# A change to a kernel

A Trainium2 kernel in Tile. Each change is traced through the code before it is run; then its result is given, and at the end why.

## The inputs

The reference program's inputs, by name, type and shape:

~~~text
x: float32 [4, 512, 512]
ctx_2048: float32 [4, 512, 512]
mask_BxS2_bk0: bool [4, 512]
L0_attn_q_w: float32 [512, 512]
L0_attn_q_b: float32 [512]
L0_attn_kv_w: float32 [1024, 512]
L0_attn_kv_b: float32 [1024]
L0_attn_o_w: float32 [512, 512]
L0_xattn_gamma: float32 []
L0_ffn_w_gate: float32 [2048, 512]
L0_ffn_w_up: float32 [2048, 512]
L0_ffn_w_down: float32 [512, 2048]
L1_attn_Wqkv: float32 [512, 1536]
L1_attn_bqkv: float32 [1536]
L1_attn_Wo: float32 [512, 512]
L1_attn_bo: float32 [512]
L1_ffn_gate_up_packed: int32 [2816, 64]
L1_ffn_gate_up_scales: float16 [4, 2816]
L1_ffn_down_packed: int32 [512, 176]
L1_ffn_down_scales: float16 [11, 512]
~~~

## The kernel

This version passes the check below. Parts that the changes do not touch are left out, as marked.

~~~python
import math
from contextlib import ExitStack
import numpy as np
import concourse.bass as bass
import concourse.tile as tile
from concourse import mybir
from concourse.masks import make_identity
F32 = mybir.dt.float32
F32R = mybir.dt.float32r
F16 = mybir.dt.float16
BF16 = mybir.dt.bfloat16
I32 = mybir.dt.int32
U8 = mybir.dt.uint8
AF = mybir.ActivationFunctionType
ALU = mybir.AluOpType
AX = mybir.AxisListType
PSUM = bass.MemoryType.PSUM
B, S, D = 4, 512, 512
P = 128
NT = 4
MAGIC = 12582912.0
RSQRT_SEED = float(0x5F3759DF)
O_BUFS, T_BUFS, X_BUFS, W_BUFS = 69, 13, 12, 4
D_NEXT = 7
B_NEXT = 13
F_LOAD = 5
F_SCALED, F_ACT, F_PAIR, F_DOWN = 1, 5, 3, 9
ORDER = "A0 A1 A2 A3 B0 B1 B2 B3 C0 C1 C2 C3 D0 D1 D2 D3 E0 E1 E2 E3 F0 F1 F2 F3"
BESIDE = [("A1", "A3", "C0"), ("A3", "B0", ("B", 0)), ("B0", "B2", "C"), ("C3", "D0", "D"), ("E2", "E2", "F")]
class Pipe:
    def __init__(self):
        self.todo = []
    def later(self, n, fn, *args):
        self.todo.append([n, fn, args])
    def tick(self):
        now, self.todo = self.todo, []
        keep = []
        for e in now:
            e[0] -= 1
            if e[0] > 0:
                keep.append(e)
            else:
                e[1](*e[2])
        self.todo = keep + self.todo
    def drain(self):
        while self.todo:
            self.tick()
            yield
class Net:
    def __init__(self, ctx, tc, args):
        self.tc = tc
        self.nc = tc.nc
        self.a = args
        self.n = 0
        pool = lambda name, **kw: ctx.enter_context(tc.tile_pool(name=name, **kw))
        self.const = pool("const", bufs=1)
        self.op = pool("op", bufs=O_BUFS)
        self.tp = pool("tp", bufs=T_BUFS)
        self.xp = pool("xp", bufs=X_BUFS)
        self.wp_ = pool("wp", bufs=W_BUFS)
        self.small = pool("small", bufs=4)
        self.psum = pool("psum", bufs=8, space=PSUM)
        nc = self.nc
        self.ident = self.c("ident", [P, P])
        make_identity(nc, self.ident)
        self.ident16 = self.c("ident16", [P, P], BF16)
        nc.vector.tensor_copy(self.ident16, self.ident)
        self.ones = self.c("ones", [P, P])
        nc.gpsimd.memset(self.ones, 1.0)
        scratch = lambda name, shape: nc.dram_tensor(name, shape, F32, kind="Internal").ap()
        self.had_scratch = scratch("had_scratch", (2, 2048, 512))
        self.xd = [args["x"]] + [scratch(f"x{i}", (B, S, D)) for i in range(1, 6)] + [args["out"]]
        self.bg = {}
        self.gu, self.dn = {}, []
        self.pre = {}
        self.w1 = {}
        self.mean, self.scale = {}, {}
        self.tern = {name: {} for name in self.TERNARY}
    def uid(self, s):
        self.n += 1
        return f"{s}_{self.n}"
    def sb(self, pool, tag, name, dt, cols):
        return pool.tile([P, 2048 // mybir.dt.size(dt)], dt, tag=tag, name=self.uid(name))[:, :cols]
    def o(self, name, dt=F32, cols=512):
        return self.sb(self.op, "o", name, dt, cols)
    def t(self, name, dt=F32, cols=512):
        return self.sb(self.tp, "t", name, dt, cols)
    def x(self, name):
        return self.sb(self.xp, "x", name, F32, 512)
    def w(self, name, dt=F32):
        return self.sb(self.wp_, "w", name, dt, 512)
    def s(self, tag, cols, bufs=4):
        return self.small.tile([P, cols], F32, tag=tag, bufs=bufs, name=self.uid(tag))
    def c(self, name, shape, dt=F32):
        return self.const.tile(shape, dt, tag=name, name=name)
    def pa(self, name):
        return self.psum.tile([P, 512], F32, tag="p", name=self.uid(name))
    def pb(self, name, dt=F32):
        return self.psum.tile([P, 2048 // mybir.dt.size(dt)], dt, tag="p", name=self.uid(name))
    def split(self, src, name, lo_eng=None, hi_eng=None):
        nc = self.nc
        hi = self.o(name + "h", F32R)
        lo = self.o(name + "l", F32R)
        if hi_eng is None or hi_eng is nc.scalar:
            nc.scalar.copy(hi, src)
        else:
            hi_eng.tensor_copy(hi, src)
        (lo_eng or nc.vector).tensor_tensor(lo, src, hi.bitcast(F32), ALU.subtract)
        return hi, lo
    def mm3(self, out, pairs, start=True):
        nc = self.nc
        n = len(pairs)
        for i, ((lh, ll), (rh, rl)) in enumerate(pairs):
            nc.tensor.matmul(out, lh, rh, start=start and i == 0, stop=False)
            nc.tensor.matmul(out, lh, rl, start=False, stop=False)
            nc.tensor.matmul(out, ll, rh, start=False, stop=i == n - 1)
    @staticmethod
    def cols(pair, c):
        return pair[0][:, c], pair[1][:, c]
    def rsqrt(self, ve, s):
        nc = self.nc
        sh, y, t = s[:, 0:4], s[:, 4:8], s[:, 8:12]
        nc.vector.tensor_scalar(sh.bitcast(I32), ve.bitcast(I32), 1, None, ALU.logical_shift_right)
        nc.vector.tensor_scalar(y.bitcast(I32), sh.bitcast(I32), -1.0, RSQRT_SEED, ALU.mult, ALU.add)
        for _ in range(3):
            nc.vector.tensor_tensor(t, y, y, ALU.mult)
            nc.vector.scalar_tensor_tensor(t, t, -0.5, ve, ALU.mult, ALU.mult)
            nc.vector.scalar_tensor_tensor(y, t, 1.5, y, ALU.add, ALU.mult)
        return y
    def ln_stats(self, y, i, ln):
        nc = self.nc
        nc.vector.bn_stats(ln[:, 8:14], y)
        nc.vector.bn_aggr(ln[:, 2 * i : 2 * i + 2], ln[:, 8:14])
    def ln_tile(self):
        return self.s("ln", 32, 3)
    def ln_rsqrt(self, ln):
        nc = self.nc
        ve = ln[:, 16:20]
        nc.vector.tensor_scalar(ve, ln[:, 0:8].rearrange("p (i two) -> p i two", two=2)[:, :, 1], 1e-5, None, ALU.add)
        self.rsqrt(ve, ln[:, 20:32])
    def finish(self, pipe, ys, ln, phase, b):
        nc = self.nc
        self.ln_rsqrt(ln)
        def norm(i):
            nc.vector.tensor_scalar(ys[i], ys[i], ln[:, 2 * i : 2 * i + 1], ln[:, 24 + i : 25 + i], ALU.subtract, ALU.mult)
        def store(i):
            nc.sync.dma_start(self.xd[phase + 1][b, i * P : (i + 1) * P, :], ys[i])
        for i in range(NT):
            pipe.later(3, norm, i)
            pipe.later(4, store, i)
    def transpose4(self, srcs, j, name):
        pt = self.pb(name)
        for i in range(NT):
            self.nc.tensor.transpose(pt[:, i * P : (i + 1) * P], srcs[i][:, j * P : (j + 1) * P], self.ident)
        return pt
    def load(self, t, ap):
        self.nc.sync.dma_start(t, ap)
        return t
    def load_x(self, phase, b):
        return [self.load(self.x("x"), self.xd[phase][b, i * P : (i + 1) * P, :]) for i in range(NT)]
    def load_pairs(self, pipe, srcs, name, res, lag=3):
        fs = [self.load(self.o(name), ap) for ap in srcs]
        for n, f in enumerate(fs):
            pipe.later(lag + n // 2, lambda f=f: res.append(self.split(f, name, lo_eng=self.nc.gpsimd)))
    def feature_major(self, pipe, x, name, res):
        for k in range(NT):
            pipe.tick()
            pt = self.transpose4(x, k, name)
            pipe.later(1, lambda pt=pt: res.append(self.split(pt, name)))
            yield
# ... lines 171 to 176 left out
        fs = {}
# ... lines 178 to 183 left out
        self.wp = {}
# ... lines 185 to 188 left out
    def l0_attn_wvo(self, pipe):
        nc = self.nc
        self.wvo = []
        ow, vw = [[self.wp[nm, k] for k in range(NT)] for nm in ("ow", "vw")]
        for m in range(NT):
            pipe.tick()
            ps = self.pa("wvo")
            self.mm3(ps, [(self.cols(vw[k], slice(m * P, (m + 1) * P)), ow[k]) for k in range(NT)])
            pipe.later(1, lambda ps=ps: self.wvo.append(self.split(ps, "wvo")))
            yield
# ... lines 199 to 201 left out
        ps = self.pb("bvo")
# ... lines 203 to 212 left out
        self.wp = {}
    def l0_attn(self, b):
        nc, a = self.nc, self.a
        pipe = Pipe()
        xT = self.pre.pop(("xT", b))
        qk = ([], [])
        def evac(ps, w, m):
# ... lines 220 to 223 left out
            nc.sync.dma_start(sw[64:128, :], z[0:64, :])
            def turn():
                nc.vector.tensor_tensor(z, z, self.rope_cos, ALU.mult)
                nc.gpsimd.tensor_tensor(sw, sw, self.rope_sin, ALU.mult)
            def join():
                nc.gpsimd.tensor_tensor(z, z, sw, ALU.add)
                qk[w].append(self.split(z, "qk"))
# ... lines 231 to 258 left out
        def soft(ps, i):
            nc.vector.tensor_reduce(sm[:, i : i + 1], ps, AX.X, ALU.max, negate=True)
            e = self.o("ae")
            nc.scalar.activation(e, ps, AF.Exp, bias=sm[:, i : i + 1], accum_out=sm[:, 4 + i : 5 + i])
            es.append(e)
# ... lines 264 to 279 left out
        def add(ps, i):
            nc.vector.scalar_tensor_tensor(x[i], ps, r[:, i : i + 1], x[i], ALU.mult, ALU.add)
            self.ln_stats(x[i], i, ln)
# ... lines 283 to 294 left out
        pipe = Pipe()
        def pair(f):
            hi, lo = self.t("kh", F32R), self.o("kl", F32R)
            nc.scalar.copy(hi, f)
            nc.gpsimd.tensor_tensor(lo, f, hi.bitcast(F32), ALU.subtract)
            kl.append(lo)
            pipe.later(1, spread, hi)
        def spread(hi):
            for h in range(2):
                k = self.o("kd")
                for o in range(2):
                    nc.sync.dma_start(k[o * 64 : o * 64 + 64, :], hi.bitcast(F32)[h * 64 : h * 64 + 64, :])
                kd.append(k.bitcast(F32R))
# ... lines 308 to 315 left out
    def l0_xattn(self, b):
        nc = self.nc
        pipe = Pipe()
# ... lines 319 to 323 left out
        def stacks(n):
            hi, lo = self.t("qh", F32R), self.t("ql", F32R)
            nc.scalar.activation(hi, x[n], AF.Copy, scale=0.125)
            nc.vector.scalar_tensor_tensor(lo, x[n], 0.125, hi.bitcast(F32), ALU.mult, ALU.subtract)
            us[n] = []
            for h in range(2):
                u = self.o("qu")
                for o in range(2):
                    src = lo if o != h else hi
                    nc.sync.dma_start(u[o * 64 : o * 64 + 64, :], src.bitcast(F32)[h * 64 : h * 64 + 64, :])
                us[n].append(u.bitcast(F32R))
        def soft(ps, sm, h, i, es):
            nc.vector.tensor_reduce(sm[:, h : h + 1], ps, AX.X, ALU.max, negate=True)
            e = self.o("be")
            nc.scalar.activation(e, ps, AF.Exp, bias=sm[:, h : h + 1], accum_out=sm[:, 2 + h : 3 + h])
            es[h].append(e)
        def norm(sm, es, i):
            nc.vector.reciprocal(sm[:, 4:6], sm[:, 2:4])
            for h in range(2):
                nc.gpsimd.tensor_scalar(es[h][i], es[h][i], sm[:, 4 + h : 5 + h], 1.0, ALU.mult, ALU.mult)
        def turn(n, es, j, po):
            pTs = []
            for h in range(2):
                pt = self.transpose4(es[h], j, "bT")
                pT = self.t("bpT")
                (nc.scalar.copy if h == 0 or j % 2 else nc.vector.tensor_copy)(pT, pt)
                pTs.append(pT)
            pipe.later(1, out, n, j, po, pTs)
        def out(n, j, po, pTs):
            if j == 0:
                po.append(self.pb("bo"))
            for h in range(2):
                c = n * P + h * 64
                nc.tensor.matmul(po[0][h * 64 : h * 64 + 64, :], cT[j][:, c : c + 64], pTs[h], start=j == 0, stop=j == NT - 1)
            if j == NT - 1:
                pipe.later(1, add, n, po[0])
        def add(n, ps):
            nc.vector.scalar_tensor_tensor(x[n], ps, self.gamma, x[n], ALU.mult, ALU.add)
            self.ln_stats(x[n], n, ln)
# ... lines 363 to 366 left out
        for n in range(NT):
            u, es, po = us.pop(n), [[], []], []
            for i in range(NT):
                pipe.tick()
                if (n, i) == (0, 2) and b + 1 < B:
                    self.bg["B", b + 1] = self.l0_xattn_ctx(b + 1)
                if b + 1 < B and ("B", b + 1) in self.bg:
                    next(self.bg["B", b + 1], None)
                if i == 0 and n + 2 < NT:
                    stacks(n + 2)
                sm = self.s("bsm", 6, 8)
                for h in range(2):
                    ps = self.pa("bs")
                    c = slice(i * P, (i + 1) * P)
                    q = slice(h * 64, h * 64 + 64)
                    nc.tensor.matmul(ps, u[h][:, c], kd[2 * n + h], start=True, stop=False)
                    nc.tensor.matmul(ps, u[h][q, c], kl[n][q, :], start=False, stop=True)
                    pipe.later(1, soft, ps, sm, h, i, es)
                pipe.later(1, norm, sm, es, i)
                pipe.later(6, turn, n, es, i, po)
                yield "next" if 4 * n + i == B_NEXT else None
        yield from pipe.drain()
        self.finish(pipe, x, ln, 1, b)
        yield from pipe.drain()
    TERNARY = ("wg_t", "wu_t", "wd_t")
    def ternary_chunks(self, name):
        w = self.a[name]
        return [(k, c, w[k * P : (k + 1) * P, c * 512 : (c + 1) * 512]) for c in range(w.shape[1] // 512) for k in range(w.shape[0] // P)]
    def l0_ffn_scales(self):
        nc = self.nc
        self.had = self.c("had", [P, P], F32R)
        self.had16 = self.load(self.c("had16", [P, P]), self.a["had16"])
        f = self.w("had")
        nc.gpsimd.dma_start(f[:, 0:P], self.a["had"])
        pipe = Pipe()
        pipe.later(3, nc.vector.tensor_copy, self.had, f[:, 0:P])
        for name in self.TERNARY:
            chunks = self.ternary_chunks(name)
            part = self.c(name + "_abs", [P, len(chunks)])
            def absum(f, n):
                nc.vector.tensor_reduce(part[:, n : n + 1], f, AX.X, ALU.add, apply_absolute_value=True)
            for n, (k, c, ap) in enumerate(chunks):
                pipe.tick()
                pipe.later(1, absum, self.load(self.w("tw"), ap), n)
                yield
            yield from pipe.drain()
            m = self.c(name + "_mean", [P, 4])
            nc.vector.tensor_reduce(m[:, 2:3], part, AX.X, ALU.add)
            yield
            ps = self.pb("tot")
            nc.tensor.matmul(ps[:, 0:1], self.ones, m[:, 2:3], start=True, stop=True)
            yield
            nc.vector.tensor_scalar(m[:, 0:1], ps[:, 0:1], 1.0 / (len(chunks) * P * 512), 1e-5, ALU.mult, ALU.max)
            nc.vector.reciprocal(m[:, 1:2], m[:, 0:1])
            self.mean[name], self.scale[name] = m[:, 0:1], m[:, 1:2]
    def l0_ffn_weights(self):
        nc = self.nc
        yield from self.bg["C0"]
        pipe = Pipe()
        order = [("wg_t", x) for x in self.ternary_chunks("wg_t")]
        up = [("wu_t", x) for x in self.ternary_chunks("wu_t")]
        order = [e for c in range(4) for e in order[4 * c : 4 * c + 4] + up[4 * c : 4 * c + 4]]
        order += [("wd_t", x) for x in self.ternary_chunks("wd_t")]
        cur = []
        def quant(name, k, c, f):
            nc.vector.tensor_scalar(f, f, self.scale[name], MAGIC, ALU.mult, ALU.add)
            nc.vector.tensor_scalar(f, f, MAGIC + 1.0, MAGIC - 1.0, ALU.min, ALU.max)
            pipe.later(1, put, name, k, c, f)
        def put(name, k, c, f):
            if not cur:
                cur.append(self.o("tb", BF16, 1024))
            o = cur[0][:, 0:512] if len(cur) == 1 else cur[0][:, 512:1024]
            cur.append(o)
            nc.scalar.activation(o, f, AF.Copy, bias=-MAGIC)
            self.tern[name][k, c] = o
            if len(cur) == 3:
                cur.clear()
        for name, (k, c, ap) in order:
            pipe.tick()
            pipe.later(1, quant, name, k, c, self.load(self.w("tw"), ap))
            yield
        yield from pipe.drain()
    def l0_ffn(self, b):
        nc = self.nc
        pipe = Pipe()
        x = self.load_x(2, b)
        self.need("C", lambda: "wd_t" in self.scale)
        yield
        yield
        cm = self.s("cm", 40, 2)
        am, a1, sc, cs, f2 = (cm[:, 4 * n : 4 * n + 4] for n in range(5))
        for i in range(NT):
            nc.vector.tensor_reduce(am[:, i : i + 1], x[i], AX.X, ALU.max, apply_absolute_value=True)
            if i % 2:
                yield
        nc.gpsimd.tensor_scalar(a1, am, 1e-5, 1.0 / 128.0, ALU.max, ALU.mult)
        nc.vector.reciprocal(sc, a1)
        nc.vector.tensor_scalar(cs, a1, self.mean["wu_t"], 1.0 / math.sqrt(2048.0), ALU.mult, ALU.mult)
        dgs = self.t("dg")
        for i in range(NT):
            nc.vector.tensor_scalar(dgs[:, i * P : (i + 1) * P], self.ident, a1[:, i : i + 1], None, ALU.mult)
        qs = []
        for i in range(NT):
            f = self.t("qf")
            nc.vector.tensor_scalar(f, x[i], sc[:, i : i + 1], MAGIC, ALU.mult, ALU.add)
            q = self.t("q", BF16, 512)
            nc.vector.tensor_scalar(q, f, MAGIC, 127.0, ALU.subtract, ALU.min)
            qs.append(q)
            if i % 2:
                yield
        ps = self.pb("arow")
        nc.tensor.matmul(ps, self.ones, dgs, start=True, stop=True)
        arow = self.o("arow")
        nc.scalar.activation(arow, ps, AF.Copy, scale=self.mean["wg_t"])
        yield
        qT = []
        for k in range(0, NT, 2):
            pt = self.pb("qT", BF16)
            for kk in range(2):
                for i in range(NT):
                    nc.tensor.transpose(pt[:, kk * 512 + i * P : kk * 512 + (i + 1) * P], qs[i][:, (k + kk) * P : (k + kk + 1) * P], self.ident16)
            q = self.o("qT", BF16, 1024)
            nc.scalar.copy(q, pt)
            qT += [q[:, 0:512], q[:, 512:1024]]
            yield
        scratch = self.had_scratch[b % 2]
        def gate(o, pg, pu):
            g = self.t("g")
            nc.vector.tensor_tensor(g, pg, arow, ALU.mult)
            nc.scalar.activation(g, g, AF.Silu)
            pipe.later(2, up, o, pu, g)
        def up(o, pu, g):
            nc.vector.tensor_tensor(g, pu, g, ALU.mult)
            hi, lo = self.t("hh", F32R), self.t("hl", F32R)
            nc.scalar.copy(hi, g)
            nc.gpsimd.tensor_tensor(lo, g, hi.bitcast(F32), ALU.subtract)
            pipe.later(2, had, o, hi, lo)
        def had(o, hi, lo):
            ph = self.pb("ph")
            nc.tensor.matmul(ph, self.had, hi, start=True, stop=False)
            nc.tensor.matmul(ph, self.had, lo, start=False, stop=True)
            pipe.later(1, keep, o, ph)
        def keep(o, ph):
            w = self.t("hw")
            nc.scalar.copy(w, ph)
            pipe.later(2, lambda: nc.sync.dma_start(scratch[o * P : (o + 1) * P, :], w))
        tern = self.tern
        for o in range(16):
            pipe.tick()
            c, m = o // 4, slice((o % 4) * P, (o % 4) * P + P)
            self.need("C", lambda: (3, c) in tern["wu_t"])
            pg, pu = self.pa("pg"), self.pa("pu")
            for k in range(NT):
                nc.tensor.matmul(pg, tern["wg_t"][k, c][:, m], qT[k], start=k == 0, stop=k == NT - 1)
            for k in range(NT):
                nc.tensor.matmul(pu, tern["wu_t"][k, c][:, m], qT[k], start=k == 0, stop=k == NT - 1)
            pipe.later(1, gate, o, pg, pu)
            yield "next" if o == 6 else None
        yield from pipe.drain()
        z = [self.load(self.o("z"), scratch.rearrange("(i c b) t -> c i b t", i=16, c=16)[c]) for c in range(16)]
        ln = self.ln_tile()
        yield
        yield
        q2T = {}
        def amax(am, i, g, ps, fs):
            nc.vector.tensor_reduce(am[:, g : g + 1], ps, AX.X, ALU.max, apply_absolute_value=True)
            f = self.o("q2f")
            nc.scalar.copy(f, ps)
            fs.append(f)
        def scales(am, i, fs):
            a2, s2 = am[:, 4:5], am[:, 5:6]
            nc.vector.tensor_reduce(a2, am[:, 0:4], AX.X, ALU.max)
            nc.vector.tensor_scalar(a2, a2, cs[:, i : i + 1], None, ALU.mult)
            nc.vector.tensor_scalar(a2, a2, 1e-5, 1.0 / 128.0, ALU.max, ALU.mult)
            nc.vector.reciprocal(s2, a2)
            nc.vector.tensor_scalar(s2, s2, cs[:, i : i + 1], None, ALU.mult)
            nc.gpsimd.tensor_scalar(f2[:, i : i + 1], a2, self.mean["wd_t"], None, ALU.mult)
            for half in range(2):
                pipe.later(1 + half, quant, i, half, fs, s2)
        def quant(i, half, fs, s2):
            q = self.t("q2", BF16, 1024)
            for g in range(2):
                f = fs[half * 2 + g]
                (nc.gpsimd if half else nc.vector).tensor_scalar(f, f, s2, MAGIC, ALU.mult, ALU.add)
                nc.vector.tensor_scalar(q[:, g * 512 : g * 512 + 512], f, MAGIC, 127.0, ALU.subtract, ALU.min)
            pipe.later(2, turn, i, half, q)
        def turn(i, half, q):
            pt = self.pb("q2T", BF16)
            for c in range(8):
                nc.tensor.transpose(pt[:, c * P : (c + 1) * P], q[:, c * P : (c + 1) * P], self.ident16)
            pipe.later(1, flip, i, half, pt)
        def flip(i, half, pt):
            q = self.o("q2T", BF16, 1024)
            nc.scalar.copy(q, pt)
            q2T[i, half] = q
            if half:
                pipe.later(2, down, i)
        def down(i):
            ps = self.pb("dn")
            for c in range(16):
                nc.tensor.matmul(ps, q2T[i, c // 8][:, (c % 8) * P : (c % 8) * P + P], tern["wd_t"][c, 0], start=c == 0, stop=c == 15)
            pipe.later(1, add, i, ps)
        def add(i, ps):
            nc.vector.scalar_tensor_tensor(x[i], ps, f2[:, i : i + 1], x[i], ALU.mult, ALU.add)
            self.ln_stats(x[i], i, ln)
        self.need("C", lambda: (15, 0) in tern["wd_t"])
        for i in range(NT):
            am2, fs = self.s("am2", 6), []
            for g in range(4):
                pipe.tick()
                ps = self.pb("had2")
                for c in range(4):
                    nc.tensor.matmul(ps[:, c * P : (c + 1) * P], z[g * 4 + c][:, i * P : (i + 1) * P], self.had16, start=True, stop=True)
                pipe.later(1, amax, am2, i, g, ps, fs)
                yield
            pipe.later(2, scales, am2, i, fs)
        yield "next"
        yield from pipe.drain()
        self.finish(pipe, x, ln, 2, b)
        yield from pipe.drain()
    def l1_attn_weights(self):
        nc, a = self.nc, self.a
        b1 = self.load(self.c("b1", [P, 16]), a["bqkv"])
        nc.vector.tensor_scalar(b1[:, 12:16], b1[:, 0:NT], 32.0 ** -0.5, None, ALU.mult)
        self.b1 = b1
        self.thr = self.load(self.c("thr", [P, 8]), a["thr"])
        self.m10k = self.c("m10k", [P, 1])
        nc.gpsimd.memset(self.m10k, -10000.0)
        self.negm = self.c("negm", [P, P], BF16)
        nc.gpsimd.memset(self.negm, -1e30)
        nc.gpsimd.affine_select(self.negm, self.negm, pattern=[[1, P]], compare_op=ALU.is_gt, fill=0.0, base=0, channel_multiplier=-1)
        f = self.w("after")
        nc.gpsimd.memset(f[:, 0:P], 1.0)
        nc.gpsimd.affine_select(f[:, 0:P], f[:, 0:P], pattern=[[-1, P]], compare_op=ALU.is_gt, fill=0.0, base=0, channel_multiplier=1)
        self.after = self.c("after", [P, P], F32R)
        nc.scalar.copy(self.after, f[:, 0:P])
        self.onesr = self.c("onesr", [P, P], F32R)
        nc.vector.tensor_copy(self.onesr, self.ones)
        pipe = Pipe()
        order = [(c, k, a["wqkv"][k * P : (k + 1) * P, c * 512 : (c + 1) * 512]) for c in (0, 1, 2) for k in range(NT)]
        order += [(3, k, a["wo"][k * P : (k + 1) * P, :]) for k in range(NT)]
        def put(c, k, f):
            self.w1[k, c] = self.split(f, "w1", lo_eng=nc.vector)
        for c, k, ap in order:
            pipe.tick()
            pipe.later(1, put, c, k, self.load(self.w("w1"), ap))
            yield
        yield from pipe.drain()
        ps = self.pb("bo1")
        for k in range(NT):
            bvb = self.t("bvb", cols=P)
            nc.vector.tensor_scalar(bvb, self.ones, b1[:, 8 + k : 9 + k], None, ALU.mult)
            bp = self.t("bvp", F32R, 256)
            nc.vector.tensor_copy(bp[:, 0:P], bvb)
            nc.vector.tensor_tensor(bp[:, P:256], bvb, bp.bitcast(F32)[:, 0:P], ALU.subtract)
            for n, (l, r) in enumerate(((0, 0), (0, 1), (1, 0))):
                nc.tensor.matmul(ps, bp[:, l * P : l * P + P], self.w1[k, 3][r], start=k == 0 and n == 0, stop=k == 3 and n == 2)
        self.bo1 = self.load(self.o("bo1"), a["bo"].to_broadcast([P, 512]))
        yield
        yield
        nc.vector.tensor_tensor(self.bo1, ps, self.bo1, ALU.add)
        self.w1["done"] = True
    def l1_attn(self, b):
        nc = self.nc
        pipe = Pipe()
# ... lines 632 to 639 left out
        def project(w, m):
            ps = self.pa("dq")
            self.mm3(ps, [(self.cols(self.w1[k, w], slice(m * P, (m + 1) * P)), xT[k]) for k in range(NT)])
            pipe.later(1, pair, w, m, ps)
        def pair(w, m, ps):
            f = self.t("dqf")
            if w == 0:
                nc.scalar.activation(f, ps, AF.Identity, bias=self.b1[:, 12 + m : 13 + m], scale=32.0 ** -0.5)
            else:
                nc.scalar.activation(f, ps, AF.Identity, bias=self.b1[:, NT + m : NT + m + 1])
            hi, lo = self.t("dqh", F32R), self.t("dql", F32R)
            nc.scalar.copy(hi, f)
            nc.gpsimd.tensor_tensor(lo, f, hi.bitcast(F32), ALU.subtract)
            pipe.later(1, stack, w, m, hi, lo)
        def stack(w, m, hi, lo):
            for h in range(4):
                k3 = self.o("stk")
                for r, src in enumerate((hi, lo, hi) if w == 0 else (hi, hi, lo)):
                    (nc.gpsimd if r == 2 else nc.sync).dma_start(k3[r * 32 : r * 32 + 32, :], src[h * 32 : h * 32 + 32, :].bitcast(F32))
                st[w, m * 4 + h] = k3[0:96, :].bitcast(F32R)
        v, vp = [], []
        def values(ps):
            f, hi, lo = self.o("dv"), self.o("dvh", F32R), self.o("dvl", F32R)
            nc.scalar.copy(f, ps)
            nc.scalar.copy(hi, f)
            nc.vector.tensor_tensor(lo, f, hi.bitcast(F32), ALU.subtract)
            v.append(f)
            vp.append((hi, lo))
        yield from pipe.drain()
        for w in range(2):
            pipe.tick()
            project(w, 0)
            yield
        for i in range(NT):
            pipe.tick()
            ps = self.pa("dv")
            self.mm3(ps, [(self.cols(xT[k], slice(i * P, (i + 1) * P)), self.w1[k, 2]) for k in range(NT)])
# ... lines 677 to 680 left out
        nm, den, em, rd = (dm[:, 64 * n : 64 * n + 64] for n in range(4))
        oT, cur, suf, half = [], [], {}, []
        def later_sum(i):
            ps = self.pb("suf")
            todo = [(self.after, vp[i][0]), (self.after, vp[i][1])]
            for j in range(i + 1, NT):
                todo += [(self.onesr, vp[j][0]), (self.onesr, vp[j][1])]
            for n, (l, r) in enumerate(todo):
                nc.tensor.matmul(ps, l, r, start=n == 0, stop=n == len(todo) - 1)
            pipe.later(1, keep_sum, i, ps)
        def keep_sum(i, ps):
            suf[i] = self.o("suf")
            nc.scalar.copy(suf[i], ps)
        def scores(hh):
            q3, k3 = st.pop((0, hh)), st.pop((1, hh))
            p01, p2, p3 = self.pa("ds"), self.pa("ds"), self.pa("ds")
            place = ((p01, 0), (p01, 256), (p2, 0), (p3, 0))
            for i, (ps, o) in enumerate(place):
                w = o + P * (i + 1)
                nc.tensor.matmul(ps[:, w - P : w], self.ident16, self.negm, start=i != 1, stop=False, skip_group_check=True)
            tiles = []
            for i, (ps, o) in enumerate(place):
                w = max(256, P * (i + 1))
                nc.tensor.matmul(ps[:, o : o + w], q3[:, i * P : (i + 1) * P], k3[:, 0:w], start=False, stop=True, skip_group_check=True)
                tiles.append(ps[:, o : o + P * (i + 1)])
            pipe.later(1, soft, hh, tiles)
        def soft(hh, tiles):
            n4 = nm[:, hh * 4 : hh * 4 + 4]
            e02, e1, e3 = self.t("de"), self.t("de"), self.t("de")
            es = [e02[:, 0:P], e1[:, 0 : 2 * P], e02[:, P:512], e3]
            for i in range(NT):
                ps = tiles[i]
                nc.vector.tensor_reduce(n4[:, i : i + 1], ps, AX.X, ALU.max, negate=True)
                nc.vector.tensor_tensor(n4[:, i : i + 1], n4[:, i : i + 1], self.thr[:, i : i + 1], ALU.min)
                nc.scalar.activation(es[i], ps, AF.Exp, bias=n4[:, i : i + 1], accum_out=den[:, hh * 4 + i : hh * 4 + i + 1])
            pipe.later(1, turn, hh, es)
        def turn(hh, es):
            for n, js in enumerate(((0,), (1, 3), (2,))):
                pt, o = half.pop() if n == 2 and hh % 2 else (self.pb("dT"), 0)
                at = []
                for j in js:
                    for i in range(j, NT):
                        nc.tensor.transpose(pt[:, o + (i - j) * P : o + (i - j + 1) * P], es[i][:, j * P : (j + 1) * P], self.ident)
                    at.append((hh, j, o))
                    o += (NT - j) * P
                if o < 512:
                    half.append((pt, o))
                    continue
                if n == 2:
                    at.append((hh - 1, 2, 0))
                f = self.o("dpT")
                (nc.vector.tensor_copy if n == 1 else nc.scalar.copy)(f, pt)
                for hj, j, o in at:
                    cur.append((j, hj, f[:, o : o + (NT - j) * P]))
            if hh % 4 == 3:
                pipe.later(1, values_out, cur[:])
                cur.clear()
        def values_out(cur):
            po = self.pb("do")
            for j, hj, p in sorted(cur, key=lambda c: c[:2]):
                h = hj % 4
                nc.tensor.matmul(po[h * 32 : h * 32 + 32, j * P :], v[j][:, hj * 32 : hj * 32 + 32], p, start=j == 0, stop=j == NT - 1)
            pipe.later(1, keep_out, po)
        def keep_out(po):
            f = self.o("doT")
            nc.scalar.copy(f, po)
            oT.append(f)
# ... lines 748 to 757 left out
        nc.scalar.activation(em, nm, AF.Exp, bias=self.m10k)
# ... lines 759 to 764 left out
        wide = lambda t, i: by_tile(t)[:, i, :].unsqueeze(2).to_broadcast([P, 16, 32])
        def merge(i, pt):
            o = self.o("do")
            nc.vector.tensor_tensor(o, pt, suf[i], ALU.add)
            nc.vector.tensor_tensor(hv(o), hv(o), wide(rd, i), ALU.mult)
            os.append(o)
# ... lines 771 to 782 left out
        def add(ps, i):
            nc.vector.tensor_tensor(x[i], ps, x[i], ALU.add)
            self.ln_stats(x[i], i, ln)
# ... lines 786 to 794 left out
    def l1_xattn_weights(self):
        nc = self.nc
        self.row0 = self.c("row0", [P, P], BF16)
        nc.gpsimd.memset(self.row0, 0.0)
        nc.gpsimd.memset(self.row0[0:1, :], 1.0)
    def l1_xattn(self, b):
        nc, a = self.nc, self.a
        pipe = Pipe()
# ... lines 803 to 813 left out
        pen = self.t("pen", BF16, 512)
        nc.vector.tensor_scalar(pen, mk, 1.0, 1e30, ALU.subtract, ALU.mult)
        nc.vector.tensor_reduce(valid, mk, AX.X, ALU.max)
        yield from self.feature_major(pipe, x, "ex", xT)
        yield from pipe.drain()
        self.load_pairs(pipe, rows("ctx"), "ecn", cn)
        es = []
        scale = 512.0 ** -0.5
        def soft(ps, i):
            nc.vector.tensor_reduce(em[:, i : i + 1], ps, AX.X, ALU.max, negate=True)
            nc.vector.tensor_scalar(em[:, i : i + 1], em[:, i : i + 1], scale, None, ALU.mult)
            e = self.o("ee")
            nc.scalar.activation(e, ps, AF.Exp, bias=em[:, i : i + 1], scale=scale, accum_out=em[:, 4 + i : 5 + i])
            es.append(e)
        for i in range(NT):
            pipe.tick()
            ps = self.pa("es")
            nc.tensor.matmul(ps, self.row0, pen, start=True, stop=False)
            self.mm3(ps, [(self.cols(xT[k], slice(i * P, (i + 1) * P)), cT[k]) for k in range(NT)], start=False)
            pipe.later(3, soft, ps, i)
            yield
        yield "next"
        yield from pipe.drain()
        nc.vector.reciprocal(em[:, 8:12], em[:, 4:8])
        nc.vector.tensor_scalar(em[:, 8:12], em[:, 8:12], valid, None, ALU.mult)
        pT = []
        yield from self.feature_major(pipe, es, "ep", pT)
        yield from pipe.drain()
        yield from self.value_rows(pipe, pT, cn, x, em[:, 8:12], 4, b)
    def l1_ffn_weights(self):
        nc, a = self.nc, self.a
        pipe = Pipe()
# ... lines 846 to 850 left out
        def bits(w):
            nc.vector.tensor_scalar(w, w, sh4, c6, ALU.logical_shift_left, ALU.arith_shift_right)
            nc.vector.tensor_scalar(w, w, msk4, None, ALU.bitwise_and)
            return w.bitcast(F32)
        def codes(i, u, w):
            self.gu[i, u] = self.o("gu", F32R)
            nc.vector.tensor_scalar(self.gu[i, u], bits(w), 2.0 ** 126, None, ALU.mult)
        def down(w, sc):
            f = bits(w)
            nc.vector.scalar_tensor_tensor(f, f, 2.0 ** 126, sc, ALU.mult, ALU.mult)
            self.dn.append(self.split(f, "p4", lo_eng=nc.gpsimd))
        for i in range(11):
            for u in range(2):
                pipe.tick()
                pipe.later(F_LOAD, codes, i, u, self.load(self.w("p4", I32), a["gu_p"][i, u]))
                yield
            pipe.tick()
            sc = self.load(self.t("p4s", F16), a["dn_s"][i : i + 1, :].to_broadcast([P, 512]))
            pipe.later(F_LOAD, down, self.load(self.w("p4", I32), a["dn_p"][i]), sc)
            yield
        yield from pipe.drain()
    def l1_ffn(self, b):
        nc = self.nc
        pipe = Pipe()
# ... lines 875 to 878 left out
        yield from self.feature_major(pipe, x, "fx", xT)
        yield from pipe.drain()
        acc, y, hs = [], {}, {}
        def scaled(i, u, g, ps):
            s = self.gs[:, (i * 2 + u) * 4 + g : (i * 2 + u) * 4 + g + 1]
            if g == 0:
                y[u] = self.t("fg")
                nc.scalar.activation(y[u], ps, AF.Copy, scale=s)
            elif g == 3 and u == 0:
                y2 = self.t("fg2")
                nc.scalar.activation(y2, ps, AF.Copy, scale=s)
                y[u, 2] = y2
            else:
                nc.vector.scalar_tensor_tensor(y[u], ps, s, y[u], ALU.mult, ALU.add)
            if g == 3:
                o = y.pop(u)
                if (u, 2) in y:
                    nc.gpsimd.tensor_tensor(o, o, y.pop((u, 2)), ALU.add)
                pipe.later(F_ACT, *((up, i, o) if u else (gate, o)))
        def gate(o):
            nc.scalar.activation(o, o, AF.Silu)
            y["gate"] = o
        def up(i, o):
            nc.vector.tensor_tensor(o, o, y.pop("gate"), ALU.mult)
            pipe.later(F_PAIR, pair, i, o)
        def pair(i, o):
            hi, lo = self.t("fhh", F32R), self.t("fhl", F32R)
            nc.scalar.copy(hi, o)
            nc.gpsimd.tensor_tensor(lo, o, hi.bitcast(F32), ALU.subtract)
            for t in range(NT):
                pipe.later(F_DOWN + 2 * t, down, i, t, (hi, lo))
        def down(i, t, h):
            if len(acc) <= t:
                acc.append(self.pb("facc"))
            c = slice(t * P, (t + 1) * P)
            for n, (l, r) in enumerate(((0, 0), (0, 1), (1, 0))):
                nc.tensor.matmul(acc[t], h[l][:, c], self.dn[i][r], start=i == 0 and n == 0, stop=i == 10 and n == 2)
        for i in range(11):
            self.need("F", lambda: len(self.dn) > min(10, i + 1))
            for u in range(2):
                for g in range(4):
                    pipe.tick()
                    ps = self.pa("fg")
                    for n in range(2):
                        nc.tensor.matmul(ps, self.gu[i, u][:, g * P : (g + 1) * P], xT[g][n], start=n == 0, stop=n == 1)
                    pipe.later(F_SCALED, scaled, i, u, g, ps)
                    yield
        yield "next"
        x = self.load_x(5, b)
        yield from pipe.drain()
        fm = self.s("fm", 24, 2)
        ss, ve = fm[:, 0:4], fm[:, 4:8]
        for i in range(NT):
            sq = self.t("fsq")
            nc.scalar.activation(sq, acc[i], AF.Square, accum_out=ss[:, i : i + 1])
            if i % 2:
                yield
        nc.vector.tensor_scalar(ve, ss, 1.0 / 512.0, 1e-6, ALU.mult, ALU.add)
        r = self.rsqrt(ve, fm[:, 8:20])
        ln = self.ln_tile()
        for i in range(NT):
            nc.vector.scalar_tensor_tensor(x[i], acc[i], r[:, i : i + 1], x[i], ALU.mult, ALU.add)
            self.ln_stats(x[i], i, ln)
            if i % 2:
                yield
        self.finish(pipe, x, ln, 5, b)
        yield from pipe.drain()
    def need(self, key, ready):
        while not ready():
            if next(self.bg[key], "end") == "end":
                assert ready(), key
def lanes(order, task, step):
    todo = [(e.strip("+!"), e[0] == "+", max(1, e.count("!"))) for e in order]
    plain = [name for name, _, _ in todo]
    live, done = {}, set()
    n, said = 0, 9
    while todo or live:
        if todo and len(live) < 2:
            name, soon, times = todo[0]
            before = chr(ord(name[0]) - 1) + name[1]
            if (before in done or before not in plain) and (said >= times or not live or soon):
                todo.pop(0)
                live[name] = task(name)
                last = name
                n, said = n + 1, 0
        for name, g in list(live.items()):
            word = next(g, "end")
            if word == "end":
                live.pop(name)
                done.add(name)
            elif word == "next" and name == last:
                said += 1
        step(n)
def body(tc, args, phases=range(6)):
    with ExitStack() as ctx:
        net = Net(ctx, tc, args)
        net.gamma = net.load(net.c("gamma", [P, 1]), args["gamma"].to_broadcast([P, 1]))
        if 0 in phases:
            net.l0_attn_weights()
        net.l1_xattn_weights()
        net.bg = {("B", 0): net.l0_xattn_ctx(0), "C0": net.l0_ffn_scales(), "C": net.l0_ffn_weights(), "D": net.l1_attn_weights(), "F": net.l1_ffn_weights()}
        f = [net.l0_attn, net.l0_xattn, net.l0_ffn, net.l1_attn, net.l1_xattn, net.l1_ffn]
        plain = ORDER.replace("+", "").replace("!", "").split()
        order = ORDER.split() if len(phases) == 6 else ["ABCDEF"[p] + str(b) for p in phases for b in range(B)]
        def step(n):
            if len(phases) == 6:
                for first, last, key in BESIDE:
                    if plain.index(first) < n <= plain.index(last) + 1:
                        next(net.bg[key], None)
        def start(name):
            return f["ABCDEF".index(name[0])](int(name[1]))
        lanes(order, start, step)
def layout(inp):
    f = {k: np.asarray(v) for k, v in inp.items()}
    d = {}
    half = 64
    inv = (np.float32(1.0) / np.float32(10000.0) ** (np.arange(half, dtype=np.float32) / np.float32(half))).astype(np.float32)
    fr = np.arange(S, dtype=np.float32)[:, None] * inv[None, :]
    cos, sin = np.cos(fr).astype(np.float32).T, np.sin(fr).astype(np.float32).T
    c2, s2 = np.concatenate([cos, cos], 0), np.concatenate([-sin, sin], 0)
    d["rope_cos"], d["rope_sin"] = c2, s2
    d["x"] = f["x"]
    d["x_t"] = f["x"].transpose(0, 2, 1)
# ... lines 1002 to 1010 left out
    d["wu_t"] = f["L0_ffn_w_up"].T
    d["wd_t"] = f["L0_ffn_w_down"].T.reshape(16, 16, 8, 512).transpose(1, 0, 2, 3).reshape(2048, 512)
    h2 = np.array([[1, 1], [1, -1]], np.float32)
    h16 = np.kron(np.kron(h2, h2), np.kron(h2, h2))
    d["had"] = np.kron(h16, np.kron(h2, np.kron(h2, h2)))
    d["had16"] = np.kron(h16, np.eye(8, dtype=np.float32))
    d["wqkv"] = f["L1_attn_Wqkv"]
    d["bqkv"] = np.concatenate([f["L1_attn_bqkv"].reshape(12, P).T, np.zeros((P, 4), np.float32)], 1)
# ... lines 1019 to 1034 left out
def kernel(**inputs):
    import concourse.bacc as _bacc
    from concourse.bass_utils import run_bass_kernel_spmd as _run
    nc = _bacc.Bacc("TRN2", target_bir_lowering=False, num_devices=1)
    arrays = layout(inputs)
    args = {k: nc.dram_tensor(f"in_{k}", v.shape, mybir.dt.from_np(v.dtype), kind="ExternalInput").ap() for k, v in arrays.items()}
    args["out"] = nc.dram_tensor("out_0_dram", (B, S, D), F32, kind="ExternalOutput").ap()
    with tile.TileContext(nc) as tc:
        body(tc, args)
    r = _run(nc, [{f"in_{k}": v for k, v in arrays.items()}], core_ids=[0])
    return r.results[0]["out_0_dram"]
~~~

## The check

Each version is built for the chip and then run in the instruction-level simulator with its race detector on. The run must end, and the outputs must be finite and agree with the reference within bounds. A version can fail by a data race, a semaphore race, a deadlock, NaN or inf, wrong values, a read of memory that it has not written, or a refusal by the build. The simulator fills memory that was never written with NaN and refuses most reads of bytes that still belong to an earlier tile. Tile gives a tile its slot at its first write; tiles of one tag take their slots in the order in which the code first writes them, while other ready work may be reordered; a deadlock over slots is found when the kernel is built.

## Change 1, to the kernel above

~~~diff
--- before.py
+++ after.py
@@ -21,6 +21,7 @@
 MAGIC = 12582912.0
 RSQRT_SEED = float(0x5F3759DF)
 O_BUFS, T_BUFS, X_BUFS, W_BUFS = 69, 13, 12, 4
+C_NEXT = 9
 D_NEXT = 7
 B_NEXT = 13
 F_LOAD = 5
@@ -521,66 +522,80 @@
             for k in range(NT):
                 nc.tensor.matmul(pu, tern["wu_t"][k, c][:, m], qT[k], start=k == 0, stop=k == NT - 1)
             pipe.later(1, gate, o, pg, pu)
-            yield "next" if o == 6 else None
+            yield "next" if o == C_NEXT else None
         yield from pipe.drain()
         z = [self.load(self.o("z"), scratch.rearrange("(i c b) t -> c i b t", i=16, c=16)[c]) for c in range(16)]
         ln = self.ln_tile()
         yield
         yield
-        q2T = {}
-        def amax(am, i, g, ps, fs):
-            nc.vector.tensor_reduce(am[:, g : g + 1], ps, AX.X, ALU.max, apply_absolute_value=True)
+        yield
+        acc = self.t("amx")
+        fs, q2T = [], {}
+        def amax(c, ps):
+            if c == 0:
+                nc.vector.tensor_scalar(acc, ps, 0.0, None, ALU.abs_max)
+            else:
+                nc.vector.scalar_tensor_tensor(acc, ps, 0.0, acc, ALU.abs_max, ALU.max)
             f = self.o("q2f")
             nc.scalar.copy(f, ps)
             fs.append(f)
-        def scales(am, i, fs):
-            a2, s2 = am[:, 4:5], am[:, 5:6]
-            nc.vector.tensor_reduce(a2, am[:, 0:4], AX.X, ALU.max)
-            nc.vector.tensor_scalar(a2, a2, cs[:, i : i + 1], None, ALU.mult)
-            nc.vector.tensor_scalar(a2, a2, 1e-5, 1.0 / 128.0, ALU.max, ALU.mult)
-            nc.vector.reciprocal(s2, a2)
-            nc.vector.tensor_scalar(s2, s2, cs[:, i : i + 1], None, ALU.mult)
-            nc.gpsimd.tensor_scalar(f2[:, i : i + 1], a2, self.mean["wd_t"], None, ALU.mult)
-            for half in range(2):
-                pipe.later(1 + half, quant, i, half, fs, s2)
-        def quant(i, half, fs, s2):
-            q = self.t("q2", BF16, 1024)
-            for g in range(2):
-                f = fs[half * 2 + g]
-                (nc.gpsimd if half else nc.vector).tensor_scalar(f, f, s2, MAGIC, ALU.mult, ALU.add)
-                nc.vector.tensor_scalar(q[:, g * 512 : g * 512 + 512], f, MAGIC, 127.0, ALU.subtract, ALU.min)
-            pipe.later(2, turn, i, half, q)
-        def turn(i, half, q):
-            pt = self.pb("q2T", BF16)
-            for c in range(8):
-                nc.tensor.transpose(pt[:, c * P : (c + 1) * P], q[:, c * P : (c + 1) * P], self.ident16)
-            pipe.later(1, flip, i, half, pt)
-        def flip(i, half, pt):
-            q = self.o("q2T", BF16, 1024)
-            nc.scalar.copy(q, pt)
-            q2T[i, half] = q
-            if half:
-                pipe.later(2, down, i)
-        def down(i):
-            ps = self.pb("dn")
-            for c in range(16):
-                nc.tensor.matmul(ps, q2T[i, c // 8][:, (c % 8) * P : (c % 8) * P + P], tern["wd_t"][c, 0], start=c == 0, stop=c == 15)
-            pipe.later(1, add, i, ps)
+        for c in range(16):
+            if c % 2 == 0:
+                pipe.tick()
+            ps = self.pb("had2")
+            nc.tensor.matmul(ps, self.had16, z[c], start=True, stop=True)
+            pipe.later(1, amax, c, ps)
+            if c % 2:
+                yield
+        yield from pipe.drain()
+        pt = self.pb("amT")
+        for i in range(NT):
+            nc.tensor.transpose(pt[:, i * P : (i + 1) * P], acc[:, i * P : (i + 1) * P], self.ident)
+        am2 = self.s("am2", 8, 2)
+        a2, s2 = am2[:, 0:4], am2[:, 4:8]
+        nc.vector.tensor_reduce(a2, pt.rearrange("p (i f) -> p i f", i=NT), AX.X, ALU.max)
+        nc.vector.tensor_tensor(a2, a2, cs, ALU.mult)
+        nc.vector.tensor_scalar(a2, a2, 1e-5, 1.0 / 128.0, ALU.max, ALU.mult)
+        nc.vector.reciprocal(s2, a2)
+        nc.vector.tensor_tensor(s2, s2, cs, ALU.mult)
+        nc.gpsimd.tensor_scalar(f2, a2, self.mean["wd_t"], None, ALU.mult)
+        dg = self.t("dg")
+        for i in range(NT):
+            nc.vector.tensor_scalar(dg[:, i * P : (i + 1) * P], self.ident, s2[:, i : i + 1], None, ALU.mult)
+        yield
+        ps = self.pb("srow")
+        nc.tensor.matmul(ps, self.ones, dg, start=True, stop=True)
+        srow = self.t("srow")
+        nc.scalar.copy(srow, ps)
+        yield
+        def quant(c):
+            f = fs[c]
+            (nc.vector if c % 4 == 3 else nc.gpsimd).tensor_tensor(f, f, srow, ALU.mult)
+            pipe.later(1, rounds, c, f)
+        def rounds(c, f):
+            nc.vector.tensor_scalar(f, f, 127.0, MAGIC, ALU.min, ALU.add)
+            if c % 2 == 0:
+                q2T[c // 2] = self.o("q2T", BF16, 1024)
+            nc.scalar.activation(q2T[c // 2][:, (c % 2) * 512 : (c % 2) * 512 + 512], f, AF.Copy, bias=-MAGIC)
+        for c in range(16):
+            if c % 4 == 0:
+                pipe.tick()
+            quant(c)
+            if c % 4 == 3:
+                yield
+        yield from pipe.drain()
         def add(i, ps):
             nc.vector.scalar_tensor_tensor(x[i], ps, f2[:, i : i + 1], x[i], ALU.mult, ALU.add)
             self.ln_stats(x[i], i, ln)
         self.need("C", lambda: (15, 0) in tern["wd_t"])
         for i in range(NT):
-            am2, fs = self.s("am2", 6), []
-            for g in range(4):
-                pipe.tick()
-                ps = self.pb("had2")
-                for c in range(4):
-                    nc.tensor.matmul(ps[:, c * P : (c + 1) * P], z[g * 4 + c][:, i * P : (i + 1) * P], self.had16, start=True, stop=True)
-                pipe.later(1, amax, am2, i, g, ps, fs)
-                yield
-            pipe.later(2, scales, am2, i, fs)
-        yield "next"
+            pipe.tick()
+            ps = self.pb("dn")
+            for c in range(16):
+                o = (c % 2) * 512 + i * P
+                nc.tensor.matmul(ps, q2T[c // 2][:, o : o + P], tern["wd_t"][c, 0], start=c == 0, stop=c == 15)
+            pipe.later(1, add, i, ps)
+            yield
         yield from pipe.drain()
         self.finish(pipe, x, ln, 2, b)
         yield from pipe.drain()
@@ -953,7 +968,7 @@
     live, done = {}, set()
     n, said = 0, 9
     while todo or live:
-        if todo and len(live) < 2:
+        if todo and len(live) < (3 if todo[0][0][0] in "CD" else 2):
             name, soon, times = todo[0]
             before = chr(ord(name[0]) - 1) + name[1]
             if (before in done or before not in plain) and (said >= times or not live or soon):
~~~

### Trace

1. The hunks, in order.
 - New constant `C_NEXT = 9`.
 - `l0_ffn`: "next" moves from `o == 6` to `o == 9`; one more `yield` after the z loads.
 - The second Hadamard becomes `matmul(ps, self.had16, z[c])`, 16 PSUM tiles of tag "p", with a running maximum in `acc` (tag "t") and 16 `q2f` tiles (tag "o").
 - New `pt` "amT" (p), `am2` with 8 columns and 2 bufs, `dg` (t), `srow` (p and t), 8 `q2T` tiles (o, BF16 1024); `quant`/`rounds` replace the token-major quantisation and the BF16 transposes.
 - The down matmuls read `q2T[c // 2]` at column `(c % 2) * 512 + i * P`; the closing `yield "next"` is gone.
 - `lanes`: the limit of live tasks is 3 when the next task is a C or a D, otherwise 2.

2. Layout of the new Hadamard. Before, `ps[token, j] = sum_p z[c][p, token] * had16[p, j]`. Now `ps[j, token] = sum_p had16[p, j] * z[c][p, token]`, which is the transpose of the same block. The output is 512 fp32 columns, exactly one bank. The old down matmul used the transposed block of chunk c with `tern["wd_t"][c, 0]`; the new one takes chunk c, tokens `i * P` onward. c = 0, i = 0 gives columns 0..127 of `q2T[0]`; c = 7, i = 2 gives 768..895 of `q2T[3]`; c = 15, i = 3 gives 896..1023 of `q2T[7]`. The widths fit 1024, and the values match.

3. Maximum. c = 0 writes `acc` as |ps|; c = 1..15 take the max of |ps| and `acc`, with one PSUM input each, which the PSUM page's limit on VectorE allows. `acc[j, token]` is then transposed per 128 tokens, so `pt[token, i*128 + j]`, and the reduce over f gives `a2[token, i]`. `cs` is [P, 4] in the same layout. This agrees with the old `scales`. `acc` is complete: c = 14 and 15 are handled in the drain's tick before `pt`.

4. Row of scales. `dg` block i is ident times `s2[:, i]`; ones times `dg` puts `s2[token]` on every partition. `f * srow`, min 127, plus MAGIC, then minus MAGIC: clamping at 127 before rounding gives the same integer as rounding and then clamping. GpSimd reads `f` and `srow`, both in SBUF. No numeric fault here.

5. Are the `q2T` tiles written before they are read? `rounds` for even c creates the tile and odd c fills the other half, in list order of the pipe; the drain finishes c = 12..15. All 1024 columns are written. Closed by `yield from pipe.drain()` ahead of `add`.

6. Next, the third lane. Which small tags are sized for two tasks? `cm = self.s("cm", 40, 2)` has two slots and lives from the first amax reduce to the last `add`, which reads `f2[:, i : i + 1]`, a slice of `cm`. `ln` has 3 bufs and the x pool 12, that is 4 per task. Can three C tasks be live together?

7. Count the calls of one C task (call k ends at its k-th yield):
 - 1, 2: the first yields. 3, 4: `cm` first written, reduces into `am`. 5, 6: a1, `dgs` (t), qf and q (t). 7: `arow` (p, o). 8, 9: qT.
 - 10 + o for o = 0..15, so "next" (o = 9) is call 19 and o = 15 is call 25.
 - Drain: the last o needs ticks 1, 3, 5, 6, 8, hence calls 26..33. Call 34: z loads; 35, 36: yields.
 - 37..44: the 16 had2 matmuls, two per call; 45: drain; 46: `amT`, `am2`, `dg`; 47: `srow`; 48..51: quant; 52: drain; 53..56: dn; 57: last add; 58..61: finish.
 `need` advances a background generator without yielding, so it does not change these counts.

8. Launch times, with call k of C0 at time k. C0 says "next" at time 19. At the top of the next trip `said >= times` holds, B1 is done since B3 has been launched under a limit of two live tasks, and at most C0 and B3 are live if B2 has ended. If B2 still lingered, C1 could be delayed. The tail of B2 after "next" is 2 trips plus two short drains, and B3 has run 14 score trips plus 19 trips of C0 in that time, so B2 has ended. C1 call k is at time 19 + k.

9. C1 says "next" at time 38. At time 39 the head of the list is C2, before is "B2", which is done. B3, past its "next" since time 0, has only two trips and its drains left, so it has ended. Live is C0 and C1, and `len(live) < 3` is true. C2 starts, with call k at time 38 + k. C0 does not end until time 62. So three C tasks are live from 39 on.

10. What does C2 ask for? Its `cm` is first written in call 3, time 41: the third tile of a tag with 2 slots. It must wait for the release of C0's `cm`, whose last readers are C0's `add` instructions, traced at times 54..57. The wait alone is legal, provided that C0 can reach those adds without anything of C2.

11. Can it? Tiles of tag "t" are first written in code order. C2's `dgs = self.t("dg")` is traced at call 5, time 43. It reads `a1`, which reads `am` in C2's `cm`, so it cannot run before C0's `cm` is released. C0's own `dg = self.t("dg")` comes in call 46, time 46, after it in the tag's order; `srow` (t) follows at 47. The same holds of tag "p": C2's `arow` PSUM at time 45 reads `dgs` and precedes C0's `amT` at time 46.

12. Close the chain. C0's `amT` and `dg` stand behind C2's blocked tiles; `srow` needs `dg`; `quant` needs `srow`; `rounds` needs `quant`; the dn matmuls need `q2T`; `add` needs dn; the release of C0's `cm` needs `add`; C2's `am`, and with it `dgs`, needs that release. That is a cycle. Could other ready work break it? Reordering does not let a later tile of a tag take its first write ahead of an earlier one. Extra slots in "t" or "p" do not help, since the block is the order and not the count.

13. Does a small error in the counts matter? C2's first t tile would have to come after C0's last needed t, p and o tiles, the latest being the dn PSUM at times 53..56. The gap is about ten trips, more than any plausible miscount. In the version before, the limit of 2 meant that C2 started only after C0 had ended, so two `cm` slots sufficed.

14. Remaining places. `had_scratch[b % 2]`: C2's first stores into half 0 come about time 55, while C0's z loads are at time 34; this is ordered by tracking if at all, and is not reached. `am2` with 2 bufs is short-lived. `had16` is loaded in plain fp32 and matched with fp32 z, legal as before.

15. Weighing: arithmetic, layouts and operands hold. The third live C task against two `cm` slots makes a slot cycle on every schedule, found while the kernel is built. The residual doubt is whether `abs_max` or some builder check refuses earlier. The forecast is a deadlock.

Verdict before the run: it deadlocks (chance of passing: 5 in 100).

### Result

The version deadlocked.

~~~text
DeadlockException: Deadlock detected!
Tile after_1842_7012 (needed by I-7013, InstMemset from kernel.py::614) is waiting for a slot of tag 'w' of pool 'wp' (bufs=4); all of that tag's slots are held by tw_1120_4477, tw_1705_6509, tw_1707_6515, tw_1708_6520.
Tile cm_1605_6141 (needed by I-6142, InstTensorReduce from kernel.py::460) is waiting for a slot of tag 'cm' of pool 'small' (bufs=2); all of that tag's slots are held by cm_1323_5185, cm_1437_5616.
Tile x_1838_6994 (needed by I-6995, InstDMACopy from kernel.py::158) is waiting for a slot of tag 'x' of pool 'xp' (bufs=12); all of that tag's slots are held by x_1303_5116, x_1304_5118, x_1305_5120, x_1306_5122, x_1419_5560, x_1420_5562, x_1421_5564, x_1422_5566, x_1579_6065, x_1580_6067, x_1581_6069, x_1582_6071.
If the tiles on a line above must be live at the same time, raise bufs= for their tag or give some of them another tag.
  line 1057, in kernel: with tile.TileContext(nc) as tc:
~~~

## Trying a fix

Steps 9 to 12 found it: cm_1605_6141 is C2's, and the two slots of tag cm are held by C0's cm_1323_5185 and C1's cm_1437_5616. C3's x_1838_6994 waits behind them. The widened lane limit is the fault; a third cm slot would leave pool op overbooked by an early D0.

~~~diff
--- before.py
+++ after.py
@@ -969,5 +969,5 @@
     n, said = 0, 9
     while todo or live:
-        if todo and len(live) < (3 if todo[0][0][0] in "CD" else 2):
+        if todo and len(live) < 2:
             name, soon, times = todo[0]
             before = chr(ord(name[0]) - 1) + name[1]
~~~

C2 now starts only after C0 has ended, so two cm slots suffice, and D0 starts near call 43 of C3, when its 16 z tiles have mostly become q2f tiles. The new risk is tag o: 32 w1 tiles beside the ternary tiles, C2's 16 and C3's 3 count to about 69 of 69 at the worst trip. Tag t is also near 13 where two C tasks overlap. Both counts look just sufficient, though D0's left-out lines leave doubt. Chance of passing: 77 in 100.

The patched version was refused by the build.

~~~text
DOES NOT COMPILE: (TensorScalarPtr: I-5997)Source Kernel "kernel:"File "kernel.py",line 536 [INTERNAL_ERROR] [NCC_IXCG864] ISA check failed
 6# 0x0000564B01D3959B in bin/walrus_driver
[cut]
~~~

### A second try, on top of the first

The first try removed the slot deadlock: the kernel now gets through scheduling, and a refusal that it hid shows. The back end's ISA check NCC_IXCG864 rejects I-5997, a TensorScalarPtr from line 536; the message is cut after its stack. Counted from the hunk header, line 536 is the change's `nc.vector.tensor_scalar(acc, ps, 0.0, None, ALU.abs_max)`. Printed calls of that form with a missing second operation use other operations, so `abs_max` is the likely cause. The same operation stands two lines below in `scalar_tensor_tensor`, and is replaced too. A repair must keep the running maximum of magnitudes without `abs_max`: `max(acc, f, -f)` gives it. Reading the SBUF copy `f` allows both inputs at c = 0, where two PSUM inputs would be wrong.

~~~diff
--- before.py
+++ after.py
@@ -533,10 +533,9 @@
         fs, q2T = [], {}
         def amax(c, ps):
-            if c == 0:
-                nc.vector.tensor_scalar(acc, ps, 0.0, None, ALU.abs_max)
-            else:
-                nc.vector.scalar_tensor_tensor(acc, ps, 0.0, acc, ALU.abs_max, ALU.max)
             f = self.o("q2f")
             nc.scalar.copy(f, ps)
+            if c:
+                nc.vector.tensor_tensor(acc, f, acc, ALU.max)
+            nc.vector.scalar_tensor_tensor(acc, f, -1.0, f if c == 0 else acc, ALU.mult, ALU.max)
             fs.append(f)
         for c in range(16):
~~~

At c = 0 `acc` becomes max(-f, f), and each later block folds in f and then -f, so the values equal the intended absolute maximum exactly. All inputs lie in SBUF and start at partition 0, and no tile is added. The remaining risks are the ISA's acceptance of `mult` with `max`, which no printed `scalar_tensor_tensor` uses, and faults that only the simulator would show, since the build stopped before the run. Both seem small. Chance of passing: 86 in 100.

The patched version passed the check.

The run confirms that both faults are gone and the values pass; the patched version was not run on a chip. The lane line cures the cycle but probably adds more order than needed: it gives up the third lane for C and D alike. `cm = self.s("cm", 40, 3)` would be another place for the C tasks. That this "would leave pool op overbooked by an early D0" is a guess resting on left-out lines of `l1_attn`, and no run tested it.

## Why change 1 failed

The rule that decides the deadlock is in the check's text: tiles of one tag are first written in code order. A blocked tile of a younger task therefore holds back later tiles of its tag that an older task needs in order to end. Before the change, the limit of two live tasks matched the two slots of `cm`: a third C task could start only after the first was fully traced.

There is a second route into the same cycle. C0's `need("C", ...)` resumes the weights late, so their `tb` tiles in tag "o" queue behind C2's `arow`, and C0's last matmuls read those chunks.

The second fault is of another kind. The build's ISA check judges each instruction by itself, after the slots are settled, so a deadlock hides its refusals. Both `abs_max` lines were replaced together, and the kernel then passed. That the operation itself was refused is the likely reading; no run separates the two lines.

On a chip. The build stops while the instructions are being ordered, so no program exists and nothing reaches a chip.

The trace in hindsight. Steps 9 to 12 decided the deadlock, and the counts of steps 7 to 10 hold on a recount of the calls.

Missing was the second route, by the `wd_t` chunks; it likely explains part of the `w` line. Step 8 rested on partly left-out `l0_xattn` for B2's end. On step 14's `had_scratch`, with two lanes the race detector found nothing.

Step 15's doubt about `abs_max` was sound in substance, though not in order: the slot deadlock came first, and the ISA check refused line 536 once it was gone. The patched version passed with the new Hadamard, its transposed scales and the new quantisation in place, so steps 2 to 4 hold for its values, with the maximum formed by other operations.

To carry over. When a change to a task scheduler lets one more instance of a task be live, compare every per-task tag's `bufs` with the new number. For a tag that is short, check whether the oldest task, or a background generator whose results it needs, still has tiles to write in tags where the blocked task's tiles come first. After a deadlock is mended, expect the build's later checks to judge the new instructions for the first time.
